# First-pass normalisation: square root on ScalarE and reciprocal on VectorE in place of the GpSimd power, with semaphores and counts renumbered

A Trainium2 kernel in raw Bass, reviewed for correctness before it was run.

## The reference

~~~python
import numpy as np
import jax
import jax.numpy as jnp
def _softmax(x, axis=-1):
    return jax.nn.softmax(x, axis=axis)
def _gelu(x):
    return jax.nn.gelu(x, approximate=True)
def _silu(x):
    return jax.nn.silu(x)
def _sigmoid(x):
    return jax.nn.sigmoid(x)
def _layernorm(x, axis=-1, eps=1e-05):
    m = jnp.mean(x, axis=axis, keepdims=True)
    v = jnp.var(x, axis=axis, keepdims=True)
    return (x - m) / jnp.sqrt(v + eps)
def _scatter_add(tgt, idx, src, axis=0):
    return tgt.at[idx].add(src)
def _segment_sum(src, seg, n):
    return jax.ops.segment_sum(src, seg, n)
kernel_name = 'mk_adj_resnorm_d4_adj_r2_22e05a'
def setup_inputs(seed: int=0):
    np.random.seed(seed)
    _w = jnp.asarray
    def _rec_inputs():
        import jax
        import jax.numpy as jnp
        _gk = jax.random.key(seed)
        x = -0.0005207 + 1.001 * jax.random.normal(jax.random.fold_in(_gk, 1), (4096, 128), jnp.float32)
        _w = (1.0 + jnp.arange(4096, dtype=jnp.float32)) ** (-0.5)
        _w = _w / _w.mean()
        _pij = jnp.clip(0.000976562 * _w[:, None] * _w[None, :], 0.0, 1.0)
        _a = jax.random.uniform(jax.random.fold_in(_gk, 2), (4096, 4096)) < _pij
        _a = jnp.logical_or(_a, jnp.eye(4096, dtype=bool))
        _af = _a.astype(jnp.float32)
        _af = _af * jax.random.uniform(jax.random.fold_in(_gk, 3), (4096, 4096), jnp.float32, 0.05, 1)
        adj = _af
        return (x, adj)
    x, adj = _rec_inputs()
    def _L0_gnn_setup():
        import jax, jax.numpy as jnp
        import numpy as np
        key = jax.random.key(seed)
        k1, k2, k3, k4 = jax.random.split(key, 4)
        n, in_dim, out_dim = (8192, 128, 128)
        h = jax.random.normal(k1, (n, in_dim), dtype=jnp.float32)
        adj = jax.random.uniform(k2, (n, n), dtype=jnp.float32)
        W_self = jax.random.normal(k3, (in_dim, out_dim), dtype=jnp.float32) * (1.0 / np.sqrt(in_dim))
        W_neigh = jax.random.normal(k4, (in_dim, out_dim), dtype=jnp.float32) * (1.0 / np.sqrt(in_dim))
        return {'h': h, 'adj': adj, 'W_self': W_self, 'W_neigh': W_neigh}
    _L0_gnn_all = _L0_gnn_setup()
    _L0_gnn_in = {k: v for k, v in _L0_gnn_all.items() if k in ('W_self', 'W_neigh')}
    del _L0_gnn_all
    def _L1_gnn_setup():
        import jax, jax.numpy as jnp
        import numpy as np
        N = 8192
        F_IN = 128
        F_OUT = 128
        key = jax.random.key(seed)
        k1, k2, k3, k4 = jax.random.split(key, 4)
        features = jax.random.normal(k1, (N, F_IN), dtype=jnp.float32)
        adj = jax.random.uniform(k2, (N, N), dtype=jnp.float32)
        kernel = jax.random.normal(k3, (F_IN, F_OUT), dtype=jnp.float32) * 0.02
        bias = jax.random.normal(k4, (F_OUT,), dtype=jnp.float32) * 0.02
        return {'features': features, 'adj': adj, 'kernel': kernel, 'bias': bias}
    _L1_gnn_all = _L1_gnn_setup()
    _L1_gnn_in = {k: v for k, v in _L1_gnn_all.items() if k in ('kernel', 'bias')}
    del _L1_gnn_all
    def _L2_gnn_setup():
        import jax, jax.numpy as jnp
        import numpy as np
        N = 4096
        D = 128
        key = jax.random.key(seed)
        kx, ka, kw1, kw2 = jax.random.split(key, 4)
        x = jax.random.normal(kx, (N, D), dtype=jnp.float32)
        A = jax.random.uniform(ka, (N, N), dtype=jnp.float32)
        s = 0.05
        W1 = jax.random.normal(kw1, (D, D), dtype=jnp.float32) * s
        b1 = jnp.zeros((D,), dtype=jnp.float32)
        W2 = jax.random.normal(kw2, (D, D), dtype=jnp.float32) * s
        b2 = jnp.zeros((D,), dtype=jnp.float32)
        return {'x': x, 'A': A, 'W1': W1, 'b1': b1, 'W2': W2, 'b2': b2}
    _L2_gnn_all = _L2_gnn_setup()
    _L2_gnn_in = {k: v for k, v in _L2_gnn_all.items() if k in ('W1', 'b1', 'W2', 'b2')}
    del _L2_gnn_all
    def _L3_gnn_setup():
        import jax, jax.numpy as jnp
        import numpy as np
        N = 8192
        U = 128
        AVG_DEGREE = 32
        key = jax.random.key(seed)
        kx, ka, kw = jax.random.split(key, 3)
        x = jax.random.normal(kx, (N, U), dtype=jnp.float32)
        adj = (jax.random.uniform(ka, (N, N)) < AVG_DEGREE / N).astype(jnp.float32)
        W = jax.random.normal(kw, (U, U), dtype=jnp.float32) * 0.05
        b = jnp.zeros((U,), dtype=jnp.float32)
        return {'x': x, 'adj': adj, 'W': W, 'b': b}
    _L3_gnn_all = _L3_gnn_setup()
    _L3_gnn_in = {k: v for k, v in _L3_gnn_all.items() if k in ('W', 'b')}
    del _L3_gnn_all
    return {'x': x, 'adj': adj, 'L0_gnn_W_self': _L0_gnn_in['W_self'], 'L0_gnn_W_neigh': _L0_gnn_in['W_neigh'], 'L1_gnn_kernel': _L1_gnn_in['kernel'], 'L1_gnn_bias': _L1_gnn_in['bias'], 'L2_gnn_W1': _L2_gnn_in['W1'], 'L2_gnn_b1': _L2_gnn_in['b1'], 'L2_gnn_W2': _L2_gnn_in['W2'], 'L2_gnn_b2': _L2_gnn_in['b2'], 'L3_gnn_W': _L3_gnn_in['W'], 'L3_gnn_b': _L3_gnn_in['b']}
def reference(x, adj, L0_gnn_W_self, L0_gnn_W_neigh, L1_gnn_kernel, L1_gnn_bias, L2_gnn_W1, L2_gnn_b1, L2_gnn_W2, L2_gnn_b2, L3_gnn_W, L3_gnn_b):
    import jax
    import jax.numpy as jnp
    def _L0_gnn_ref(h, adj, W_self, W_neigh):
        import jax, jax.numpy as jnp
        import numpy as np
        deg = jnp.clip(jnp.sum(adj, axis=1, keepdims=True), 1.0)
        h_neigh = adj @ h / deg
        return h @ W_self + h_neigh @ W_neigh
    def _L1_gnn_ref(features, adj, kernel, bias):
        import jax, jax.numpy as jnp
        import numpy as np
        N = 8192
        F_IN = 128
        F_OUT = 128
        xw = features @ kernel
        out = adj @ xw
        return jax.nn.relu(out + bias)
    def _L2_gnn_ref(x, A, W1, b1, W2, b2):
        import jax, jax.numpy as jnp
        import numpy as np
        N = 4096
        D = 128
        h = jax.nn.relu(jnp.matmul(A, jnp.matmul(x, W1)) + b1)
        h = jax.nn.relu(jnp.matmul(A, jnp.matmul(h, W2)) + b2)
        return h
    def _L3_gnn_ref(x, adj, W, b):
        import jax, jax.numpy as jnp
        import numpy as np
        N = 8192
        U = 128
        AVG_DEGREE = 32
        adj = jax.lax.stop_gradient(adj)
        neigh1 = adj @ x
        x1 = jax.nn.swish(neigh1 @ W + b)
        neigh2 = adj @ x1
        x2 = jax.nn.swish(neigh2 @ W + b)
        return x2
    x = _layernorm(x + _L0_gnn_ref(x, adj, L0_gnn_W_self, L0_gnn_W_neigh), axis=-1)
    x = _layernorm(x + _L1_gnn_ref(x, adj, L1_gnn_kernel, L1_gnn_bias), axis=-1)
    x = _layernorm(x + _L2_gnn_ref(x, adj, L2_gnn_W1, L2_gnn_b1, L2_gnn_W2, L2_gnn_b2), axis=-1)
    x = _layernorm(x + _L3_gnn_ref(x, adj, L3_gnn_W, L3_gnn_b), axis=-1)
    return x
_drawn_inputs = setup_inputs
def setup_inputs(seed=0):
    import zlib
    import numpy as np
    out = dict(_drawn_inputs(seed))
    spreads = {'L2_gnn_b1': (0.0, 0.1), 'L2_gnn_b2': (0.0, 0.1), 'L3_gnn_b': (0.0, 0.1)}
    factors = {}
    for name, (base, spread) in spreads.items():
        noise = np.random.default_rng([zlib.crc32(name.encode()), seed]).standard_normal(out[name].shape)
        drawn = base * np.exp(spread * noise) if base else spread * noise
        out[name] = jnp.asarray(drawn.astype(out[name].dtype))
    for name, factor in factors.items():
        out[name] = (out[name] * factor).astype(out[name].dtype)
    return out
~~~

## The kernel before

This version passed the check below.

Parts that the change does not touch are left out, as marked.

~~~python
import concourse.bass as bass
from concourse import mybir
from contextlib import ExitStack
def kernel_body(
    nc: bass.Bass,
    adj_tiles: bass.AP,
    x_blocks: bass.AP,
    x_t: bass.AP,
    W_self: bass.AP,
    W_neigh: bass.AP,
    L1_kernel: bass.AP,
    L1_bias: bass.AP,
    W1: bass.AP,
    b1: bass.AP,
    W2: bass.AP,
    b2: bass.AP,
    L3_W: bass.AP,
    L3_b: bass.AP,
    out: bass.AP,
):
    fp32 = mybir.dt.float32
    fp32r = mybir.dt.float32r
    ALU = mybir.AluOpType
    ACT = mybir.ActivationFunctionType
    P = 128
    D = x_t.shape[0]
    N = x_t.shape[1]
    CHUNKS, TILES = adj_tiles.shape[0], adj_tiles.shape[1]
    CW = N // CHUNKS
    BPC = CW // P
    BPT = 2
    TW = BPT * CW
    PASSES = 6
    LAST = PASSES - 1
    RAW = 8
    SPLIT = 8
    BANKS = 8
    EPS = 1e-5
    NORM = [0, 1, 3, 5]
    ONE, BOTH, FIRST, SECOND, WHOLE = range(5)
    FIRST_ORDER = [
# ... lines 42 to 56 left out
    NEXT_ORDER = (
# ... lines 58 to 64 left out
    TAIL_ORDER = (
# ... lines 66 to 68 left out
    LAST_TAIL_ORDER = (
# ... lines 70 to 73 left out
    LAST_ORDER = (
# ... lines 75 to 80 left out
    THIRD_ORDER = [
        *NEXT_ORDER[:10], (0, 1, 2, ONE), *NEXT_ORDER[10:11], *NEXT_ORDER[11:], *TAIL_ORDER
    ]
    ORDERS = [FIRST_ORDER, NEXT_ORDER + TAIL_ORDER, THIRD_ORDER, NEXT_ORDER + TAIL_ORDER] + [NEXT_ORDER + LAST_TAIL_ORDER, LAST_ORDER]
    def chunk(p, i):
        return i if p % 2 == 0 else CHUNKS - 1 - i
    STEPS = []
    PRODUCTS = []
    TAKEN = set()
    for s in range(PASSES):
        for ahead, i, q, kind in ORDERS[s]:
# ... lines 92 to 99 left out
            if kind in (BOTH, FIRST):
                TAKEN.add((p + 1, chunk(p, i), chunk(p, q)))
            g = len(STEPS)
            whole = kind == WHOLE
            STEPS += [(p, chunk(p, i), chunk(p, q), h, whole) for h in range(2)]
# ... lines 105 to 107 left out
    TOTAL = len(STEPS)
    SPLIT_NO = {g: s for s, g in enumerate(g for g in range(TOTAL) if not STEPS[g][4])}
    SPLIT_STEP = list(SPLIT_NO)
    DEG_STEPS = [g for g in range(TOTAL) if STEPS[g][0] == 0]
    DEG_FIRST = {STEPS[g][1]: g for g in reversed(DEG_STEPS)}
    DEG_LAST = {STEPS[g][1]: g for g in DEG_STEPS}
    DEG_NO = {g: d for d, g in enumerate(g for g in DEG_STEPS if g not in DEG_FIRST.values())}
    DEG_NO.update({g: DEG_NO[g + 1] for r, g in DEG_FIRST.items()})
    EARLY_NO = {g: e for e, g in enumerate(g for g, ahead in PRODUCTS if ahead)}
    LAST_USE = {g: at for at, (g, ahead) in enumerate(PRODUCTS)}
    X_FIRST = {}
# ... lines 119 to 121 left out
    X_ORDER = list(X_FIRST.values())
    RESIDUAL_FROM = max(DEG_STEPS) + 1
    SUM_OF = [(STEPS[g][0] + ahead, STEPS[g][1]) for g, ahead in PRODUCTS]
    BEGUN = {}
    ENDED = {}
# ... lines 127 to 129 left out
    FINISH = sorted(ENDED, key=ENDED.get)
    FINISH_NO = {key: m for m, key in enumerate(FINISH)}
    F_COUNT = [sum(1 - ahead for g, ahead in PRODUCTS[:ENDED[key] + 1]) for key in FINISH]
    FIRST_ENDED = [ENDED[key] for key in FINISH if key[0] == 0]
    COLUMN_END = {k: max(at for at, (g, ahead) in enumerate(PRODUCTS) if STEPS[g][0] + ahead == LAST - 1 and STEPS[g][2] == k)
                  for k in range(CHUNKS)}
    SPLIT_SLOT = {}
    SPLIT_BEFORE = {}
# ... lines 138 to 145 left out
    PARTS = 8
    ROWS_AT = [
        10, 18, 35, 48, 87, 140, 155, 183
    ]
    DEGREES_AT = [
        25, 35, 63, 87, 110, 137, 157, 185
    ]
    WEIGHT_AT = [
# ... lines 154 to 157 left out
    X_HI_AT = [
        0, 1, 2, 3, 96, 98, 160, 161
    ]
    SELF_AT = [
        97, 242, 369, 512, 649, 864, 920, 1064
    ]
    SUM_AT = [
# ... lines 165 to 168 left out
    SILU_AT = 32 * [None] + [
        3014, 3052, 3086, 3174, 3254, 3349, 3430, 3670, 3814, 3862, 3918, 3965, 3998, 4054, 4097, 4100
    ]
    SCALE_AT = [
# ... lines 173 to 176 left out
    OP_HI_AT = [
# ... lines 178 to 181 left out
    X_LO_AT = [
        8, 32, 40, 80, 112, 120, 152, 176
    ]
    FOLD_AT = [
        200, 289, 440, 568, 680, 808, 904, 1048
    ]
    RDEG_AT = [
        216, 296, 464, 584, 688, 816, 920, 1072
    ]
    BIAS_AT = [
# ... lines 192 to 195 left out
    RESIDUAL_AT = 40 * [None] + [
        3814, 3862, 3910, 3950, 3966, 4030, 4097, 4099
    ]
    NORM_AT = [
# ... lines 200 to 203 left out
    OP_AT = [
# ... lines 205 to 208 left out
    SCALED_AT = [
        240, 328, 504, 640, 720, 848, 952, 1088
    ]
    VAR_AT = [
        241, 368, 513, 648, 744, 872, 976, 1104
    ]
    FREE_AT = {
# ... lines 216 to 219 left out
    W_RES_STEP = 10
    WARM = 8
    FINAL = PASSES * CHUNKS - 1
    END = max(u for u in SCALE_AT + NORM_AT if u) // PARTS + 1
    BANK = {}
    BEFORE = {}
    free = [(b, None) for b in range(BANKS)]
    held = []
    for at in range(WEIGHT_AT[-1] + 1):
# ... lines 229 to 234 left out
        for user in users:
# ... lines 236 to 240 left out
            until = {"rows": at + 4, "z": WEIGHT_AT[m] + 4, "second": at + 4, "tail": at + 4, "sum": ENDED[FINISH[m]] + 3}[kind]
            if kind in FREE_AT and m < len(FREE_AT[kind]):
                until = FREE_AT[kind][m]
            held.append((until, BANK[user], user))
    ctx = ExitStack()
    with ctx:
        def sb(name, shape, dt=fp32):
            return ctx.enter_context(nc.sbuf_tensor(name, shape, dt))
        def pb(name, shape):
            return ctx.enter_context(nc.psum_tensor(name, shape, fp32))
        def sem(name):
            return ctx.enter_context(nc.semaphore(name))
# ... lines 253 to 280 left out
        moments = sb("moments", [P, 2, BPC, 2])
        var_eps = sb("var_eps", [P, 2, BPC])
        rstd = sb("rstd", [P, 2, BPC])
        shift = sb("shift", [P, 2, BPC])
        row_sum = sb("row_sum", [P, BPC])
        row_mean = sb("row_mean", [P, BPC])
        z_sum = sb("z_sum", [P, BPC])
        neg_mean = sb("neg_mean", [P, 2, BPC])
        square_sum = sb("square_sum", [P, 2, BPC])
        eps = sb("eps", [P, 1])
        acc = pb("acc", [P, BANKS, CW])
        WEIGHTS = [(w_res[:], W_self), (w_neigh[:], W_neigh), (w_l1[:], L1_kernel), (w_1[:], W1), (w_2[:], W2),
# ... lines 293 to 296 left out
        W_OF = [w_neigh, w_l1, w_1, w_2, w_3, w_3]
        B_OF = [None, b_l1, b_1, b_2, b_3, b_3]
        x_loaded = [sem(f"x_loaded{k}") for k in range(CHUNKS)]
        x_first_loaded = sem("x_first_loaded")
        raw_first_loaded = sem("raw_first_loaded")
        raw_loaded = [sem(f"raw_loaded{s}") for s in range(RAW)]
        w_loaded = sem("w_loaded")
        w_rest_loaded = sem("w_rest_loaded")
        xt_loaded = sem("xt_loaded")
        stored = sem("stored")
        last_stored = sem("last_stored")
        idle_zeroed = sem("idle_zeroed")
        ident_zeroed = sem("ident_zeroed")
        ident_ready = sem("ident_ready")
        ones_ready = sem("ones_ready")
        half_ready = sem("half_ready")
        w_res_ready = sem("w_res_ready")
        hi_ready = sem("hi_ready")
        lo_ready = sem("lo_ready")
        f_done = sem("f_done")
        e_done = sem("e_done")
        deg_step = sem("deg_step")
        deg_ready = sem("deg_ready")
        rows_done = sem("rows_done")
        rows_out = sem("rows_out")
        agg_out = sem("agg_out")
        last_sum_done = sem("last_sum_done")
        last_agg_out = sem("last_agg_out")
        last_z_done = sem("last_z_done")
        last_silu_ready = sem("last_silu_ready")
        last_y_ready = sem("last_y_ready")
        last_stats_ready = sem("last_stats_ready")
        last_moments_ready = sem("last_moments_ready")
        last_var_ready = sem("last_var_ready")
        last_rstd_ready = sem("last_rstd_ready")
        last_norm_ready = sem("last_norm_ready")
        deg_rows_done = sem("deg_rows_done")
        z_done = sem("z_done")
        deg_clip = sem("deg_clip")
        rdeg_ready = sem("rdeg_ready")
        res_ready = sem("res_ready")
        zb_ready = sem("zb_ready")
        silu_ready = sem("silu_ready")
        scaled_ready = sem("scaled_ready")
        row_mean_ready = sem("row_mean_ready")
        mean_ready = sem("mean_ready")
        square_ready = sem("square_ready")
        first_var_ready = sem("first_var_ready")
        eps_ready = sem("eps_ready")
        y_ready = sem("y_ready")
        stats_ready = sem("stats_ready")
        moments_ready = sem("moments_ready")
        var_ready = sem("var_ready")
        rstd_ready = sem("rstd_ready")
        shift_ready = sem("shift_ready")
        edge_norm_ready = sem("edge_norm_ready")
        norm_ready = sem("norm_ready")
        op_hi_ready = sem("op_hi_ready")
        op_ready = sem("op_ready")
        block = ctx.enter_context(nc.Block())
        def cols(t, c):
            return t[:, c * CW:(c + 1) * CW]
        def op_cols(t, p, c):
            return t[:, p % 2, c * CW:(c + 1) * CW]
        def op_block(t, p, j):
            return t[:, p % 2, j * P:(j + 1) * P]
        def rows4(t):
            return t[:].rearrange("p (b d) -> p b d", b=BPC)
        def split_hi(s):
            slot = SPLIT_SLOT[s]
            if slot < SPLIT:
                return adj_hi[:, slot, :]
            return op_hi[:, (LAST - 1) % 2, (slot - SPLIT) * TW:(slot - SPLIT + 1) * TW]
        def split_lo(s):
            slot = SPLIT_SLOT[s]
            if slot < SPLIT:
                return adj_lo[:, slot, :]
            return op_lo[:, (LAST - 1) % 2, (slot - SPLIT) * TW:(slot - SPLIT + 1) * TW]
        def norm_no(m):
            return NORM.index(m // CHUNKS) * CHUNKS + m % CHUNKS
        def op_no(p, k):
            return X_ORDER.index(k) if p == 0 else CHUNKS + FINISH_NO[p - 1, k]
        def wait_raw(eng, g):
            eng.wait_ge(raw_loaded[g % RAW], 16 * (g // RAW + 1))
        def wait_split_free(eng, s):
            if SPLIT_BEFORE[s] is not None:
                g, ahead = PRODUCTS[SPLIT_BEFORE[s]]
                if ahead:
                    eng.wait_ge(e_done, EARLY_NO[g] + 1)
                else:
                    eng.wait_ge(f_done, g + 1)
        @block.sync
        def _(sp):
            def load_x(k):
                sp.dma_start(cols(x_rows, k), cols(x_blocks, k)).then_inc(x_loaded[k], 16)
            for g, (p, r, k, h, whole) in enumerate(STEPS):
# ... lines 393 to 398 left out
                if g >= RAW:
                    before = g - RAW
                    if STEPS[before][4]:
                        sp.wait_ge(f_done, before + 1)
                    else:
                        sp.wait_ge(lo_ready, SPLIT_NO[before] + 1)
                    if before in DEG_NO:
# ... lines 406 to 415 left out
        def _(pe):
            def take(user):
                if BEFORE[user] is not None:
# ... lines 419 to 423 left out
                    elif m < CHUNKS:
                        pe.wait_ge(scaled_ready, BPC * (m + 1))
                    else:
                        pe.wait_ge(zb_ready, m - CHUNKS + 1)
                return acc[:, BANK[user], :]
            def begin(at):
                key = SUM_OF[at]
                user = ("sum", FINISH_NO[key])
                first = BEGUN[key] == at
                return take(user) if first else acc[:, BANK[user], :], first, ENDED[key] == at
            def whole_step(at, g, k, h):
                bank, first, ends = begin(at)
# ... lines 436 to 478 left out
            def times_weight(m):
                p = FINISH[m][0]
                pe.wait_ge(agg_out, m + 1)
                if p == 0:
                    pe.wait_ge(deg_clip, m + 1)
                    bank = acc[:, BANK["z", m], :]
                else:
                    bank = take(("z", m))
                for b in range(BPC):
# ... lines 488 to 505 left out
            def last_block(m):
                p, r, k = STEPS[TOTAL - 1][:3]
                pe.wait_ge(op_ready, op_no(p, k) + 1)
                for part in range(2):
                    bank = acc[:, BANK["sum", m], 0:2 * P] if part == 0 else take(("tail", m))[:, 0:2 * P]
                    for h in range(2):
                        s = SPLIT_NO[TOTAL - 2 + h]
# ... lines 513 to 534 left out
            for at in range(WEIGHT_AT[-1] + 1):
                if at in DEGREES_AT:
                    degrees(DEGREES_AT.index(at))
                if at in WEIGHT_AT[:FINAL]:
                    if at == WEIGHT_AT[CHUNKS]:
                        pe.wait_ge(w_rest_loaded, 16 * len(WEIGHTS[2:]))
                    times_weight(WEIGHT_AT.index(at))
                if at in ROWS_AT:
# ... lines 543 to 545 left out
                    rows_of_x(ROWS_AT.index(at))
                if at == len(PRODUCTS) - BPT:
                    last_block(FINAL)
                if at >= len(PRODUCTS) - BPT:
                    continue
                g, ahead = PRODUCTS[at]
                p, r, k, h, whole = STEPS[g]
                if whole:
                    whole_step(at, g, k, h)
                else:
                    split_step(at, g, p + ahead, k, h, e_done if ahead else f_done)
        @block.scalar
        def _(act):
# ... lines 559 to 584 left out
                    act.wait_ge(y_ready, m - 2 * CHUNKS)
                bank = acc[:, BANK[("z", "second")[h], m], 0:2 * D]
                nc.scalar.activation(t_aux[:, half], bank, ACT.Silu).then_inc(last_silu_ready, 1)
            def self_rows(m):
                act.wait_ge(rows_done, m + 1)
                if m > 0:
                    act.wait_ge(y_ready, m)
                for b in range(BPC):
                    blk = slice(b * D, (b + 1) * D)
                    nc.scalar.activation(t_aux[:, blk], acc[:, BANK["rows", m], blk], ACT.Identity,
                                         accum_out=row_sum[:, b:b + 1]).then_inc(rows_out, 1)
                if m > 0:
                    act.wait_ge(mean_ready, m)
                act.wait_ge(rows_out, BPC * (m + 1))
                nc.scalar.mul(row_mean[:], row_sum[:], -1.0 / D).then_inc(row_mean_ready, 1)
                if m + 1 < CHUNKS:
                    xt_load(m + 1)
            def after(m, u):
                p, c = FINISH[m]
                if m == FINAL:
                    if u == SUM_AT[m]:
                        last_sum_out(m)
                        last_silu(m, 0)
                        last_tail_out(m)
                    if u == SILU_AT[m]:
                        last_silu(m, 1)
                    return
                if u == SUM_AT[m]:
                    sum_out(m)
                if p == 0 and u == SELF_AT[m]:
                    self_rows(m)
                if p == 0 and u == SCALED_AT[m]:
                    act.wait_ge(rdeg_ready, m + 1)
                    act.wait_ge(z_done, m + 1)
                    if m > 0:
                        act.wait_ge(mean_ready, m)
                    if m > 1:
                        act.wait_ge(edge_norm_ready, BPC * (m - 1))
                    for b in range(BPC):
                        blk = slice(b * D, (b + 1) * D)
                        nc.scalar.activation(t_y[:, m % 2, blk], acc[:, BANK["z", m], blk], ACT.Identity,
                                             scale=rdeg[:, b:b + 1], accum_out=z_sum[:, b:b + 1]).then_inc(scaled_ready, 1)
                if p == 0 and u == VAR_AT[m]:
                    if m == 0:
                        act.wait_ge(eps_ready, 1)
                    act.wait_ge(mean_ready, m + 1)
                    act.wait_ge(y_ready, m + 1)
                    if m > 0:
                        act.wait_ge(op_ready, CHUNKS + m)
                    for b in range(BPC):
                        blk = slice(b * D, (b + 1) * D)
                        nc.scalar.activation(t_x[:, blk], t_y[:, m % 2, blk], ACT.Square, bias=neg_mean[:, m % 2, b:b + 1],
                                             accum_out=square_sum[:, m % 2, b:b + 1]).then_inc(square_ready, 1)
                    act.wait_ge(square_ready, BPC * (m + 1))
                    nc.scalar.activation(var_eps[:, m % 2, :], square_sum[:, m % 2, :], ACT.Identity, bias=eps[:],
                                         scale=1.0 / D).then_inc(first_var_ready, 1)
                if p == 4 and u == SILU_AT[m]:
                    act.wait_ge(zb_ready, m - CHUNKS + 1)
                    if m > 4 * CHUNKS:
                        act.wait_ge(op_ready, m + CHUNKS)
                    nc.scalar.activation(t_x[:], t_y[:, m % 2, :], ACT.Silu).then_inc(silu_ready, 1)
                if p == LAST and u == SILU_AT[m]:
                    act.wait_ge(zb_ready, m - CHUNKS + 1)
                    if m > LAST * CHUNKS:
                        act.wait_ge(y_ready, m - 2 * CHUNKS)
                    nc.scalar.activation(t_aux[:], t_y[:, m % 2, :], ACT.Silu).then_inc(silu_ready, 1)
                if p in (0, LAST) and u == SCALE_AT[m]:
                    act.wait_ge(shift_ready, norm_no(m) % (2 * CHUNKS) + 1)
                    if p == 0 and m > 0:
                        act.wait_ge(op_ready, CHUNKS + m)
                    normed = t_x[:] if p == 0 else cols(x_rows, c)
                    for b in range(BPC):
                        blk = slice(b * D, (b + 1) * D)
                        nc.scalar.activation(normed[:, blk], t_y[:, m % 2, blk], ACT.Identity, bias=shift[:, m % 2, b:b + 1],
                                             scale=rstd[:, m % 2, b:b + 1]).then_inc(edge_norm_ready, 1)
                if p < LAST and u == OP_HI_AT[m]:
                    dst = op_cols(op_hi, p + 1, c)
                    if p == 0:
                        act.wait_ge(edge_norm_ready, BPC * (m + 1))
                        nc.scalar.copy(dst, t_x[:]).then_inc(op_hi_ready, 1)
                    if p in (1, 3):
                        act.wait_ge(norm_ready, BPC * (m % CHUNKS + 1 + (CHUNKS if p == 3 else 0)))
                        nc.scalar.copy(dst, cols(x_rows, c)).then_inc(op_hi_ready, 1)
                    if p == 2:
                        act.wait_ge(zb_ready, m - CHUNKS + 1)
                        nc.scalar.activation(dst, t_y[:, m % 2, :], ACT.Relu).then_inc(op_hi_ready, 1)
                    if p == 4:
                        act.wait_ge(silu_ready, m - 4 * CHUNKS + 1)
                        nc.scalar.copy(dst, t_x[:]).then_inc(op_hi_ready, 1)
                    if m == CHUNKS - 2:
                        for w_dst, w_src in WEIGHTS[2:]:
                            act.dma_start(w_dst, w_src).then_inc(w_rest_loaded, 16)
                if p == LAST and u == SCALE_AT[m]:
                    act.wait_ge(edge_norm_ready, BPC * (m - 4 * CHUNKS + 1))
                    act.dma_start(out[c * CW:(c + 1) * CW, :].rearrange("(b p) d -> p b d", p=P),
                                  rows4(cols(x_rows, c))).then_inc(stored, 16)
            def xt_load(m):
                if m > 0:
                    act.wait_ge(rows_done, m)
                act.dma_start(xt[:], cols(x_t, FINISH[m][1])).then_inc(xt_loaded, 16)
            k = STEPS[0][2]
            act.dma_start(cols(x_rows, k)[:, 0:2 * P], cols(x_blocks, k)[:, 0:2 * P]).then_inc(x_first_loaded, 16)
            act.dma_start(cols(x_rows, k)[:, 2 * P:CW], cols(x_blocks, k)[:, 2 * P:CW]).then_inc(x_loaded[k], 16)
            for u in range(END * PARTS):
                if u in X_HI_AT:
                    n = X_HI_AT.index(u)
                    split_x(n)
                    if n == 2:
                        for dst, src in WEIGHTS[:2]:
                            act.dma_start(dst, src).then_inc(w_loaded, 16)
                        xt_load(0)
                for m in range(PASSES * CHUNKS):
                    after(m, u)
                g = u // PARTS
                if u % PARTS == PARTS - 1 and g in SPLIT_NO:
                    s = SPLIT_NO[g]
                    wait_raw(act, g)
                    wait_split_free(act, s)
                    nc.scalar.copy(split_hi(s), raw[:, g % RAW, :]).then_inc(hi_ready, 1)
            act.wait_ge(stored, 16 * (CHUNKS - 1))
        @block.vector
        def _(dve):
            def split_x(n):
                k = X_ORDER[n]
                dve.wait_ge(op_hi_ready, n + 1)
                nc.vector.tensor_tensor(op_cols(op_lo, 0, k), cols(x_rows, k), op_cols(op_hi, 0, k).bitcast(fp32),
                                        ALU.subtract).then_inc(op_ready, 1)
            def degree(g, r):
                if g == 0:
                    dve.wait_ge(raw_first_loaded, 16)
                wait_raw(dve, g)
                src = raw[:, g % RAW, :]
                sums = deg_part[:, r % 2, :]
                if g == DEG_FIRST[r]:
                    return
                if g == DEG_FIRST[r] + 1:
                    if r > 1:
                        dve.wait_ge(deg_ready, r - 1)
                    nc.vector.tensor_tensor(sums, raw[:, (g - 1) % RAW, :], src, ALU.add).then_inc(deg_step, 1)
                else:
                    dve.wait_ge(deg_step, DEG_NO[g])
                    nc.vector.tensor_tensor(sums, sums, src, ALU.add).then_inc(deg_step, 1)
            def fold(r):
                sums = deg_part[:, r % 2, :]
                dve.wait_ge(deg_step, DEG_NO[DEG_LAST[r]] + 1)
                if r > 0:
                    dve.wait_ge(deg_rows_done, r)
                nc.vector.tensor_tensor(deg_sum[:], sums[:, 0:CW], sums[:, CW:TW], ALU.add).then_inc(deg_ready, 1)
            def moments_of(m):
                v = norm_no(m)
                for b in range(BPC):
                    nc.vector.bn_stats(stats[:, m % 2, b, :], t_y[:, m % 2, b * D:(b + 1) * D]).then_inc(stats_ready, 1)
                dve.wait_ge(stats_ready, BPC * (v - CHUNKS + 1))
                for b in range(BPC):
                    nc.vector.bn_aggr(moments[:, m % 2, b, :], stats[:, m % 2, b, :]).then_inc(moments_ready, 1)
                dve.wait_ge(moments_ready, BPC * (v - CHUNKS + 1))
                nc.vector.tensor_scalar(var_eps[:, m % 2, :], moments[:, m % 2, :, 1], EPS, None, ALU.add).then_inc(var_ready, 1)
            def last_moments(m, c, h):
                s = m % 2
# ... lines 744 to 746 left out
                if h == 0:
                    dve.wait_ge(edge_norm_ready, BPC * (m - 4 * CHUNKS - 1))
                nc.vector.tensor_tensor(y[:, half], t_aux[:, half], cols(x_rows, c)[:, half], ALU.add).then_inc(last_y_ready, 1)
                dve.wait_ge(last_y_ready, h + 1)
                for b in range(2 * h, 2 * h + 2):
                    nc.vector.bn_stats(stats[:, s, b, :], y[:, b * D:(b + 1) * D]).then_inc(last_stats_ready, 1)
                dve.wait_ge(last_stats_ready, 2 * h + 2)
                for b in range(2 * h, 2 * h + 2):
                    nc.vector.bn_aggr(moments[:, s, b, :], stats[:, s, b, :]).then_inc(last_moments_ready, 1)
                dve.wait_ge(last_moments_ready, 2 * h + 2)
                nc.vector.tensor_scalar(var_eps[:, s, 2 * h:2 * h + 2], moments[:, s, 2 * h:2 * h + 2, 1], EPS, None,
                                        ALU.add).then_inc(last_var_ready, 1)
            def last_norm(m):
                s = m % 2
                y = t_y[:, s, :]
                for h in range(2):
                    dve.wait_ge(last_rstd_ready, h + 1)
                    for b in range(2 * h, 2 * h + 2):
                        nc.vector.tensor_scalar(xt[:, b * D:(b + 1) * D], y[:, b * D:(b + 1) * D], moments[:, s, b, 0:1],
                                                rstd[:, s, b:b + 1], ALU.subtract, ALU.mult).then_inc(last_norm_ready, 1)
            def after(m, u):
                p, c = FINISH[m]
# ... lines 769 to 771 left out
                if p == 0 and u == RDEG_AT[m]:
                    dve.wait_ge(deg_rows_done, m + 1)
                    if m > 0:
                        dve.wait_ge(scaled_ready, BPC * m)
                    nc.vector.tensor_scalar(rdeg[:], acc[:, BANK["z", m], 0:BPC], 1.0, None, ALU.max).then_inc(deg_clip, 1)
                    dve.wait_ge(deg_clip, m + 1)
                    nc.vector.reciprocal(rdeg[:], rdeg[:]).then_inc(rdeg_ready, 1)
                if p == 0 and u == BIAS_AT[m]:
                    dve.wait_ge(scaled_ready, BPC * (m + 1))
                    dve.wait_ge(rows_out, BPC * (m + 1))
                    nc.vector.tensor_tensor(y, y, t_aux[:], ALU.add).then_inc(y_ready, 1)
                    dve.wait_ge(row_mean_ready, m + 1)
                    nc.vector.scalar_tensor_tensor(out=neg_mean[:, m % 2, :], in0=z_sum[:], scalar=-1.0 / D, in1=row_mean[:],
                                                   op0=ALU.mult, op1=ALU.add).then_inc(mean_ready, 1)
                if m == FINAL:
                    if u == RESIDUAL_AT[m]:
                        last_moments(m, c, 0)
                    if u == NORM_AT[m]:
                        last_moments(m, c, 1)
                        last_norm(m)
                    return
                if p > 0 and u == BIAS_AT[m]:
                    if m == CHUNKS:
                        dve.wait_ge(w_rest_loaded, 16 * len(WEIGHTS[2:]))
                    dve.wait_ge(z_done, m + 1)
                    if m > LAST * CHUNKS + 1:
                        dve.wait_ge(edge_norm_ready, BPC * (m - 4 * CHUNKS - 1))
                    nc.vector.tensor_tensor(rows4(y), rows4(acc[:, BANK["z", m], :]),
                                            B_OF[p][:].unsqueeze(1).broadcast_to([P, BPC, D]),
                                            ALU.add).then_inc(zb_ready, 1)
                if p in (1, 3) and u == BIAS_AT[m]:
                    dve.wait_ge(zb_ready, m - CHUNKS + 1)
                    if p == 1:
                        dve.wait_ge(res_ready, m - CHUNKS + 1)
                    nc.vector.scalar_tensor_tensor(out=y, in0=y, scalar=0.0, in1=cols(x_rows, c), op0=ALU.max,
                                                   op1=ALU.add).then_inc(y_ready, 1)
                    dve.wait_ge(y_ready, norm_no(m) + 1)
                    moments_of(m)
                if p == LAST and u == RESIDUAL_AT[m]:
                    dve.wait_ge(silu_ready, m - 4 * CHUNKS + 1)
                    nc.vector.tensor_tensor(y, t_aux[:], cols(x_rows, c), ALU.add).then_inc(y_ready, 1)
                    dve.wait_ge(y_ready, norm_no(m) + 1)
                    moments_of(m)
                if p == 0 and u == NORM_AT[m]:
                    dve.wait_ge(rstd_ready, norm_no(m) + 1)
                    nc.vector.tensor_tensor(shift[:, m % 2, :], neg_mean[:, m % 2, :], rstd[:, m % 2, :],
                                            ALU.mult).then_inc(shift_ready, 1)
                if p == LAST and u == NORM_AT[m]:
                    dve.wait_ge(rstd_ready, norm_no(m) + 1)
                    nc.vector.scalar_tensor_tensor(out=shift[:, m % 2, :], in0=moments[:, m % 2, :, 0], scalar=-1.0, in1=rstd[:, m % 2, :],
                                                   op0=ALU.mult, op1=ALU.mult).then_inc(shift_ready, 1)
                if p in (1, 3) and u == NORM_AT[m]:
                    dve.wait_ge(rstd_ready, norm_no(m) + 1)
                    for b in range(BPC):
                        nc.vector.tensor_scalar(x_rows[:, c * CW + b * D:c * CW + (b + 1) * D],
                                                y[:, b * D:(b + 1) * D], moments[:, m % 2, b, 0:1], rstd[:, m % 2, b:b + 1],
                                                ALU.subtract, ALU.mult).then_inc(norm_ready, 1)
                if p < LAST and u == OP_AT[m]:
                    dve.wait_ge(op_hi_ready, m + CHUNKS + 1)
                    hi = op_cols(op_hi, p + 1, c).bitcast(fp32)
                    lo = op_cols(op_lo, p + 1, c)
                    if p in (1, 3):
                        nc.vector.tensor_tensor(lo, cols(x_rows, c), hi, ALU.subtract).then_inc(op_ready, 1)
                    if p == 2:
                        nc.vector.scalar_tensor_tensor(out=lo, in0=y, scalar=0.0, in1=hi, op0=ALU.max,
                                                       op1=ALU.subtract).then_inc(op_ready, 1)
                    if p in (0, 4):
                        nc.vector.tensor_tensor(lo, t_x[:], hi, ALU.subtract).then_inc(op_ready, 1)
            nc.vector.memset(t_agg[:, 1, 0:P], 0.0).then_inc(idle_zeroed, 1)
            for u in range(END * PARTS):
                if u in X_LO_AT:
                    split_x(X_LO_AT.index(u))
                for m in range(PASSES * CHUNKS):
                    after(m, u)
                if u % PARTS < PARTS - 1:
                    continue
                g = u // PARTS
                if g == W_RES_STEP:
                    dve.wait_ge(ident_ready, 1)
                    dve.wait_ge(w_loaded, 32)
                    nc.vector.tensor_tensor(w_res[:], w_res[:], ident[:], ALU.add).then_inc(w_res_ready, 1)
                if g in SPLIT_NO:
                    s = SPLIT_NO[g]
                    dve.wait_ge(hi_ready, s + 1)
                    nc.vector.tensor_tensor(split_lo(s), raw[:, g % RAW, :], split_hi(s).bitcast(fp32),
                                            ALU.subtract).then_inc(lo_ready, 1)
                if g in DEG_NO:
                    degree(g, STEPS[g][1])
        @block.gpsimd
        def _(pool):
            nc.gpsimd.memset(ident[:], 0.0).then_inc(ident_zeroed, 1)
            pool.wait_ge(ident_zeroed, 1)
            nc.gpsimd.affine_select(out=ident[:], in_=ident[:], compare_op=ALU.not_equal, fill=1.0, base=0,
                                    pattern=[[-1, P]], channel_multiplier=1).then_inc(ident_ready, 1)
            nc.gpsimd.memset(ones[:], 1.0).then_inc(ones_ready, 1)
            nc.gpsimd.memset(eps[:], EPS).then_inc(eps_ready, 1)
            nc.gpsimd.memset(minus_half[:], -0.5).then_inc(half_ready, 1)
            pool.wait_ge(half_ready, 1)
            for m in range(len(NORM) * CHUNKS - 1):
                if CHUNKS <= m < 2 * CHUNKS:
                    c = FINISH[m][1]
                    if m == CHUNKS:
                        pool.wait_ge(f_done, RESIDUAL_FROM)
                        pool.wait_ge(op_ready, 2 * CHUNKS)
                    nc.gpsimd.tensor_tensor(cols(x_rows, c), op_cols(op_hi, 1, c).bitcast(fp32),
                                            op_cols(op_lo, 1, c).bitcast(fp32), ALU.add).then_inc(res_ready, 1)
                if m < CHUNKS:
                    pool.wait_ge(first_var_ready, m + 1)
                else:
                    pool.wait_ge(var_ready, m - CHUNKS + 1)
                nc.gpsimd.tensor_tensor(rstd[:, m % 2, :], var_eps[:, m % 2, :], minus_half[:], ALU.pow).then_inc(rstd_ready, 1)
            for h in range(2):
                half = slice(2 * h, 2 * h + 2)
                pool.wait_ge(last_var_ready, h + 1)
                nc.gpsimd.tensor_tensor(rstd[:, FINAL % 2, half], var_eps[:, FINAL % 2, half], minus_half[:, half],
                                        ALU.pow).then_inc(last_rstd_ready, 1)
def kernel(x, adj, L0_gnn_W_self, L0_gnn_W_neigh, L1_gnn_kernel, L1_gnn_bias, L2_gnn_W1, L2_gnn_b1, L2_gnn_W2,
           L2_gnn_b2, L3_gnn_W, L3_gnn_b):
    import numpy as _np
    import concourse.bacc as _bacc
    from concourse import mybir as _mybir
    from concourse.bass_utils import run_bass_kernel_spmd as _run
    P, CW, BPT = 128, 512, 2
    x, adj = _np.asarray(x), _np.asarray(adj)
    n, d = x.shape
    tiles = adj.T.reshape(n // (BPT * P), BPT, P, n // CW, CW).transpose(3, 0, 2, 1, 4)
    arrays = {
        "adj_tiles": tiles.reshape(n // CW, n // (BPT * P), P, BPT * CW),
        "x_blocks": x.reshape(n // P, P, d).transpose(1, 0, 2).reshape(P, n * d // P),
        "x_t": x.T,
        "W_self": L0_gnn_W_self, "W_neigh": L0_gnn_W_neigh, "L1_kernel": L1_gnn_kernel,
        "L1_bias": _np.asarray(L1_gnn_bias).reshape(d, 1), "W1": L2_gnn_W1,
        "b1": _np.asarray(L2_gnn_b1).reshape(d, 1), "W2": L2_gnn_W2, "b2": _np.asarray(L2_gnn_b2).reshape(d, 1),
        "L3_W": L3_gnn_W, "L3_b": _np.asarray(L3_gnn_b),
    }
    arrays = {name: _np.ascontiguousarray(a) for name, a in arrays.items()}
    nc = _bacc.Bacc("TRN2", target_bir_lowering=False, num_devices=1)
    args = [nc.dram_tensor(name, a.shape, _mybir.dt.from_np(a.dtype), kind="ExternalInput").ap()
            for name, a in arrays.items()]
    args.append(nc.dram_tensor("out", (n, d), _mybir.dt.float32, kind="ExternalOutput").ap())
    kernel_body(nc, *args)
    r = _run(nc, [arrays], core_ids=[0])
    return r.results[0]["out"]
~~~

## The change

The first layernorm took its reciprocal standard deviation from a GpSimd `pow`, which put a third engine on the path from variance to shift. This version has ScalarE produce the standard deviation directly with a `Sqrt` activation over `square_sum`, and VectorE inverts it just before it computes `shift`. A small `Sqrt` activation near the start brings in the activation table before the timed work. GpSimd now serves only the later normalisations, so waits on `rstd_ready` are rebased by `CHUNKS`.

~~~diff
--- before.py
+++ after.py
@@ -340,9 +340,11 @@
         scaled_ready = sem("scaled_ready")
         row_mean_ready = sem("row_mean_ready")
         mean_ready = sem("mean_ready")
         square_ready = sem("square_ready")
-        first_var_ready = sem("first_var_ready")
+        first_std_ready = sem("first_std_ready")
+        first_rstd_ready = sem("first_rstd_ready")
+        root_loaded = sem("root_loaded")
         eps_ready = sem("eps_ready")
         y_ready = sem("y_ready")
         stats_ready = sem("stats_ready")
         moments_ready = sem("moments_ready")
@@ -624,10 +626,8 @@
                         blk = slice(b * D, (b + 1) * D)
                         nc.scalar.activation(t_y[:, m % 2, blk], acc[:, BANK["z", m], blk], ACT.Identity,
                                              scale=rdeg[:, b:b + 1], accum_out=z_sum[:, b:b + 1]).then_inc(scaled_ready, 1)
                 if p == 0 and u == VAR_AT[m]:
-                    if m == 0:
-                        act.wait_ge(eps_ready, 1)
                     act.wait_ge(mean_ready, m + 1)
                     act.wait_ge(y_ready, m + 1)
                     if m > 0:
                         act.wait_ge(op_ready, CHUNKS + m)
@@ -635,10 +635,10 @@
                         blk = slice(b * D, (b + 1) * D)
                         nc.scalar.activation(t_x[:, blk], t_y[:, m % 2, blk], ACT.Square, bias=neg_mean[:, m % 2, b:b + 1],
                                              accum_out=square_sum[:, m % 2, b:b + 1]).then_inc(square_ready, 1)
                     act.wait_ge(square_ready, BPC * (m + 1))
-                    nc.scalar.activation(var_eps[:, m % 2, :], square_sum[:, m % 2, :], ACT.Identity, bias=eps[:],
-                                         scale=1.0 / D).then_inc(first_var_ready, 1)
+                    nc.scalar.activation(var_eps[:, m % 2, :], square_sum[:, m % 2, :], ACT.Sqrt, bias=eps[:],
+                                         scale=1.0 / D).then_inc(first_std_ready, 1)
                 if p == 4 and u == SILU_AT[m]:
                     act.wait_ge(zb_ready, m - CHUNKS + 1)
                     if m > 4 * CHUNKS:
                         act.wait_ge(op_ready, m + CHUNKS)
@@ -681,11 +681,15 @@
             def xt_load(m):
                 if m > 0:
                     act.wait_ge(rows_done, m)
                 act.dma_start(xt[:], cols(x_t, FINISH[m][1])).then_inc(xt_loaded, 16)
+            def load_root():
+                act.wait_ge(eps_ready, 1)
+                nc.scalar.activation(rstd[:, 1, 0:1], eps[:], ACT.Sqrt).then_inc(root_loaded, 1)
             k = STEPS[0][2]
             act.dma_start(cols(x_rows, k)[:, 0:2 * P], cols(x_blocks, k)[:, 0:2 * P]).then_inc(x_first_loaded, 16)
             act.dma_start(cols(x_rows, k)[:, 2 * P:CW], cols(x_blocks, k)[:, 2 * P:CW]).then_inc(x_loaded[k], 16)
+            load_root()
             for u in range(END * PARTS):
                 if u in X_HI_AT:
                     n = X_HI_AT.index(u)
                     split_x(n)
@@ -812,17 +816,19 @@
                     nc.vector.tensor_tensor(y, t_aux[:], cols(x_rows, c), ALU.add).then_inc(y_ready, 1)
                     dve.wait_ge(y_ready, norm_no(m) + 1)
                     moments_of(m)
                 if p == 0 and u == NORM_AT[m]:
-                    dve.wait_ge(rstd_ready, norm_no(m) + 1)
+                    dve.wait_ge(first_std_ready, m + 1)
+                    nc.vector.reciprocal(rstd[:, m % 2, :], var_eps[:, m % 2, :]).then_inc(first_rstd_ready, 1)
+                    dve.wait_ge(first_rstd_ready, m + 1)
                     nc.vector.tensor_tensor(shift[:, m % 2, :], neg_mean[:, m % 2, :], rstd[:, m % 2, :],
                                             ALU.mult).then_inc(shift_ready, 1)
                 if p == LAST and u == NORM_AT[m]:
-                    dve.wait_ge(rstd_ready, norm_no(m) + 1)
+                    dve.wait_ge(rstd_ready, norm_no(m) - CHUNKS + 1)
                     nc.vector.scalar_tensor_tensor(out=shift[:, m % 2, :], in0=moments[:, m % 2, :, 0], scalar=-1.0, in1=rstd[:, m % 2, :],
                                                    op0=ALU.mult, op1=ALU.mult).then_inc(shift_ready, 1)
                 if p in (1, 3) and u == NORM_AT[m]:
-                    dve.wait_ge(rstd_ready, norm_no(m) + 1)
+                    dve.wait_ge(rstd_ready, norm_no(m) - CHUNKS + 1)
                     for b in range(BPC):
                         nc.vector.tensor_scalar(x_rows[:, c * CW + b * D:c * CW + (b + 1) * D],
                                                 y[:, b * D:(b + 1) * D], moments[:, m % 2, b, 0:1], rstd[:, m % 2, b:b + 1],
                                                 ALU.subtract, ALU.mult).then_inc(norm_ready, 1)
@@ -866,20 +872,17 @@
             nc.gpsimd.memset(ones[:], 1.0).then_inc(ones_ready, 1)
             nc.gpsimd.memset(eps[:], EPS).then_inc(eps_ready, 1)
             nc.gpsimd.memset(minus_half[:], -0.5).then_inc(half_ready, 1)
             pool.wait_ge(half_ready, 1)
-            for m in range(len(NORM) * CHUNKS - 1):
-                if CHUNKS <= m < 2 * CHUNKS:
+            for m in range(CHUNKS, len(NORM) * CHUNKS - 1):
+                if m < 2 * CHUNKS:
                     c = FINISH[m][1]
                     if m == CHUNKS:
                         pool.wait_ge(f_done, RESIDUAL_FROM)
                         pool.wait_ge(op_ready, 2 * CHUNKS)
                     nc.gpsimd.tensor_tensor(cols(x_rows, c), op_cols(op_hi, 1, c).bitcast(fp32),
                                             op_cols(op_lo, 1, c).bitcast(fp32), ALU.add).then_inc(res_ready, 1)
-                if m < CHUNKS:
-                    pool.wait_ge(first_var_ready, m + 1)
-                else:
-                    pool.wait_ge(var_ready, m - CHUNKS + 1)
+                pool.wait_ge(var_ready, m - CHUNKS + 1)
                 nc.gpsimd.tensor_tensor(rstd[:, m % 2, :], var_eps[:, m % 2, :], minus_half[:], ALU.pow).then_inc(rstd_ready, 1)
             for h in range(2):
                 half = slice(2 * h, 2 * h + 2)
                 pool.wait_ge(last_var_ready, h + 1)
~~~

## The check

The check is the build for the chip, then a run in the instruction-level simulator with its race detector on. The run must end, and the outputs must be finite and agree with the reference within bounds. The ways it can end:

A. it passes
B. a data race: two accesses to the same memory (SBUF, PSUM or DRAM) that nothing orders, a PSUM bank conflict among them
C. a semaphore race: a wait that different increments can meet, or an increment or clear that is not ordered with a wait and can change what the wait sees
D. deadlock or hang: instructions wait on each other for ever, whether the build finds the cycle, the simulator stops, or the run times out
E. NaN or inf turns up in an output or on the way
F. wrong values: finite, but they differ from the reference by more than the check allows
G. a read of memory that was never written or still holds another tile's data, or an access out of bounds
H. the build refuses the kernel: no space, an operand or instruction that the hardware rules do not allow, or a check of the builder such as low-precision accumulation
I. the chip stops the program with an error

## The review, before the run

**Count of `rstd_ready`.** CHUNKS is 4096/512 = 8. GpSimd now loops `for m in range(CHUNKS, len(NORM) * CHUNKS - 1)`, that is 8 to 30, so it makes 23 increments.
- VectorE waits for `norm_no(m) - CHUNKS + 1`. For pass 1, `norm_no` starts at 8, so the first wait is 1.
- The largest is `norm_no` 30, which waits for 23. `FINAL` (31) uses `last_rstd_ready`.
- The GpSimd slot `m % 2` matches VectorE's, because `norm_no(m)` and `m` differ by a multiple of 8.
- `var_ready` counts are unchanged.

**New semaphores.** `first_std_ready` gets one ScalarE increment per m in 0..7 and is awaited at m+1. `first_rstd_ready` gets one VectorE increment per m and is awaited at m+1. Each has one producer in order. `root_loaded` is incremented once and never awaited. That is two more semaphores in total.

**`var_eps`.** ScalarE writes slot m%2 in pass 0 and VectorE's `reciprocal` reads it after `first_std_ready`.
- Reuse at m+2: ScalarE at `VAR_AT[m]` waits `op_ready >= CHUNKS + m`, so the operand of m-1 is done.
- That implies `op_hi` of m-1, the edge norm of m-1 and `shift_ready`, which VectorE issues only after `first_rstd_ready >= m`. So the reciprocal of m-2 has finished.
- Pass 1 writes the slots from VectorE, which has already waited for all eight ScalarE writes.

**`rstd`.** VectorE writes it; `shift` and ScalarE's `scale=rstd[...]` read it.
- The in-engine read after write has its own wait on `first_rstd_ready`.
- ScalarE reads after `shift_ready`, which follows that wait.
- Overwriting slot m%2 follows `first_std_ready >= m+1`, which ScalarE reaches only after the edge norm of m-1.
- The hand-over to GpSimd at m=8 is covered by `pool.wait_ge(op_ready, 2 * CHUNKS)`: all eight pass-0 operands exist, so every pass-0 read and write of `rstd` is finished.

**Least trusted place: `load_root`.** It writes `rstd[:, 1, 0:1]` from ScalarE, and nothing waits on `root_loaded`. VectorE writes the same bytes at m=1.
- The order is that the m=1 `Sqrt`, whose `first_std_ready` VectorE awaits, comes later in ScalarE's own queue. The Trainium skill's PSUM page calls that queue strict FIFO.
- The kernel already depends on a later completion covering earlier ones on PE: `z_done` counts one per m although `times_weight` loops over four blocks.
- Elsewhere it waits explicitly on both of two VectorE events (`mean_ready`, `y_ready`), so a detector that refuses in-order completion on ScalarE is the residual risk. Slot 0 is untouched.

**`neg_mean`, `square_sum`, `shift`.** `neg_mean` reaches `shift` through `mean_ready`, ScalarE and `first_std_ready`. `square_sum` is read after `square_ready >= BPC*(m+1)`. Reuse follows the same `op_ready` chain.

**`eps`.** The removed wait at m=0 is replaced by `act.wait_ge(eps_ready, 1)` in `load_root`, earlier on the same engine. GpSimd's memsets depend on nothing from ScalarE, so no cycle forms.

**GpSimd starting pass 1 earlier.** It goes straight to `f_done` and `op_ready` waits. Those alone guard the `x_rows` write: the count of 16 includes the eight VectorE splits of x, which each follow ScalarE's `op_hi_ready`. No dropped wait was needed.

**Deadlock.** VectorE blocks at the same `NORM_AT` positions on ScalarE's same `VAR_AT` positions, with one hop fewer.

**Numerics.** `Sqrt(square_sum/D + eps)` followed by `reciprocal` equals `(var+eps)^-0.5`, and the argument is positive. The Trainium skill's activation-table page on ScalarE measured `Sqrt` at up to 58 ULP on [1,2), a few parts per million, and recommends this pairing over `Rsqrt`.

**Build.** Shapes are [P,4] to [P,4] and [P,1] to [P,1], all fp32 in SBUF. `Silu` is already called without a bias, so the same form for `Sqrt` is accepted.

A 0.88, B 0.06, C 0.01, D 0.02, E 0.005, F 0.015, G 0.005, H 0.005, I 0.00.

Forecast: A

## The result

The version passed the check. It also gave the right result on a Trainium2 chip.

## Which parts matter

Each of these was run through the same check:

- the change without its part at lines 816 to 816 (from `dve.wait_ge(rstd_ready, norm_no(m) + 1)`) of the kernel before: deadlocked ("DeadlockException: Deadlock detected! / simulate(): machine quiescent with 26 timeline(s) still parked — deadlock: /   core 0 I-10697: parked on SemWait { wait: SyncWait { sync_type: semaphore, id: 167, ant_name: Some("rstd_ready"), wait_mode: sem_ge_imm, wait_value: Some(1), wait_reg: None }, receive_overhead_ns: 7 }")
- the change without its part at lines 820 to 824 (from `dve.wait_ge(rstd_ready, norm_no(m) + 1)`) of the kernel before: deadlocked ("DeadlockException: Deadlock detected! / simulate(): machine quiescent with 23 timeline(s) still parked — deadlock: /   core 0 I-11344: parked on SemWait { wait: SyncWait { sync_type: semaphore, id: 167, ant_name: Some("rstd_ready"), wait_mode: sem_ge_imm, wait_value: Some(9), wait_reg: None }, receive_overhead_ns: 7 }")

## Why

The change takes eight increments of `rstd_ready` off GpSimd and gives pass 0 its own path, so it holds only if every later wait is rebased and the new path is ordered.

**Pass-0 wait.** Leaving out the part at line 816 deadlocked, parked on `rstd_ready` with value 1. VectorE is the waiter, at m = 0, in the `NORM_AT` block just before it computes `shift`. The holder is GpSimd's first `rstd_ready` increment, in trip m = 8, which stands after `pool.wait_ge(op_ready, 2 * CHUNKS)`.

That count of 16 includes all eight pass-0 operands. Each needs `op_hi_ready`, then the edge norms, then `shift_ready`, which VectorE raises only past its wait. So VectorE waits for GpSimd and GpSimd for VectorE. The new lines wait for `first_std_ready` from ScalarE and compute the reciprocal on VectorE, which breaks the cycle.

**Later waits.** Leaving out lines 820 to 824 deadlocked with value 9. The old wait gives `norm_no(m) + 1` = 9 at m = 8, VectorE's first pass-1 normalisation. GpSimd now raises the count once per trip from m = 8, so its ninth increment is trip m = 16, behind `pool.wait_ge(var_ready, m - CHUNKS + 1)` with value 9.

The ninth `var_ready` belongs to pass 3. Pass 3 depends on pass-2 sums, and those need the operand made from the pass-1 output still blocked. Rebased, the waits run from 1 to 23 against 23 increments for trips 8 to 30; `FINAL` has `last_rstd_ready`.

**Writers of `rstd`.** Apart from `load_root`, treated below, VectorE writes it in pass 0 and GpSimd afterwards. `pool.wait_ge(op_ready, 2 * CHUNKS)` puts the first GpSimd write after every pass-0 read, since each operand follows the edge norm that read `rstd`. The `var_ready` wait ahead of that write orders it too, because a pass-1 variance needs every pass-0 operand; what a smaller count would do was not run.

**`var_eps` reuse.** ScalarE overwrites slot `m % 2` only after `act.wait_ge(op_ready, CHUNKS + m)`, so the operand of m-1 is done. That operand follows the edge norm and `shift` of m-1, which VectorE computes only after `first_rstd_ready >= m`, so the reciprocal of m-2 has finished. VectorE's read of its own `rstd` is covered by `dve.wait_ge(first_rstd_ready, m + 1)`. Dropping that wait would leave a same-engine read after write without a semaphore (not run).

**`load_root`.** It writes `rstd[:, 1, 0:1]` and nothing waits on `root_loaded`. VectorE's first write there is at m = 1, after `first_std_ready >= 2`, which a later ScalarE instruction raises. The passing run with the race detector on shows that this order was accepted. The value is overwritten before use. Its wait on `eps_ready` also replaces the one removed from the m = 0 trip.

**Not settled.** No run isolates `load_root`, the hand-over at m = 8 or the `first_rstd_ready` wait. No timing is shown, so whether the early `Sqrt` saves a table load on the critical path is open. The size of the error against the bound is not shown.

## On a chip

The Trainium skill's page "ScalarE: Activation LUTs" gives the chip's table-based `Sqrt` a loose generation budget of 65536 ULP and a measured 58 ULP on [1,2) only. The reported Trainium2 run gave the right result for the inputs used; nothing shown gives the margin.

## The review in hindsight

The forecast of A was right. The deciding step was the count: 23 increments from trips 8 to 30 against waits from 1 to 23. The two left-out runs confirm that the replaced pass-0 wait and the renumbered later waits carry the change, with parked values 1 and 9 as the old arithmetic gives. Naming `load_root` as the least trusted place and closing it through ScalarE's queue order also held.

Two supports were weaker than they read. The numerics line cites 58 ULP on [1,2), but nothing confines the variance to that interval, and the 65536 ULP budget on the same subject went unmentioned. The `z_done` precedent rests on increments that lie in lines left out; only the waits of the form `m + 1` are visible. Neither changed the outcome.

## What to carry to other kernels

When a producer drops its first trips, rebase every wait on its counter and give the dropped trips a new signal; both left-out runs here deadlocked because one group of waits kept the old values. Check the first and the last wait value against the total number of increments. If a producer's remaining trips begin behind a wait on the consumer's own progress, a consumer wait left on the old counter ahead of that progress closes a cycle.
